# ReLU attention and SiLU-gated FFN with layernorm residuals on eight cores

A Trainium2 kernel in raw Bass for eight cores, and a series of changes to it. Each change is traced through the code, then its result is given.

Each of eight cores takes half the rows of one batch: it normalises the 256 top rows into `Xn`, builds the score matrix `att` on the tensor engine, and multiplies eight row tiles by it, centred except that the first 256 rows of a batch enter as `A_l` times `Xn`. The tiles pass through four slots of `xr`, where the vector engine adds the attention output scaled by `rN`; the sum is spilled to DRAM and its normalised form is transposed into `lnfT`. The FFN then runs in ten blocks: `gu` fills `hdn` slots from `wr`, and `down` multiplies them by `dwb` slots and adds into `acc`. Several buffers lie on the same bytes through `views`, for instance `wr` and `x1r` over `xr`. Every instruction carries a list of semaphore tokens, which `emit` turns into waits on its own engine; those waits alone order the engines and the DMAs.

## The reference

~~~python
import numpy as np
import jax
import jax.numpy as jnp
def _softmax(x, axis=-1):
    return jax.nn.softmax(x, axis=axis)
def _gelu(x):
    return jax.nn.gelu(x, approximate=True)
def _silu(x):
    return jax.nn.silu(x)
def _sigmoid(x):
    return jax.nn.sigmoid(x)
def _layernorm(x, axis=-1, eps=1e-5):
    m = jnp.mean(x, axis=axis, keepdims=True)
    v = jnp.var(x, axis=axis, keepdims=True)
    return (x - m) / jnp.sqrt(v + eps)
def _scatter_add(tgt, idx, src, axis=0):
    return tgt.at[idx].add(src)
def _segment_sum(src, seg, n):
    return jax.ops.segment_sum(src, seg, n)
kernel_name = 'mk_sandwich_d1_jaxref_2048_5f0d7f'
def setup_inputs(seed: int = 0):
    np.random.seed(seed)
    _w = jnp.asarray
    def _L0_attn_setup():
        import jax, jax.numpy as jnp
        import numpy as np
        import math
        D = 256
        N = 2048
        B = 8
        N_PLUS_1 = 2048
        key = jax.random.key(seed)
        k1, k2, k3, k4, k5 = jax.random.split(key, 5)
        scale = 1.0 / math.sqrt(D)
        return {'Z_in': jax.random.normal(k1, (B, D + 1, N), dtype=jnp.float32), 'A_l': jax.random.normal(k2, (D, D), dtype=jnp.float32) * scale, 'r_l': jax.random.normal(k3, (1,), dtype=jnp.float32), 'B_l': jax.random.normal(k4, (D, D), dtype=jnp.float32) * scale, 'C_l': jax.random.normal(k5, (D, D), dtype=jnp.float32) * scale}
    _L0_attn_in = _L0_attn_setup()
    def _L0_ffn_setup():
        import jax, jax.numpy as jnp
        import numpy as np
        HIDDEN = 2048
        INTER = 5632
        B, S = (2, 2048)
        def _ternary(key, shape):
            return jax.random.randint(key, shape, -1, 2).astype(jnp.float32)
        key = jax.random.key(seed)
        ks = jax.random.split(key, 7)
        x = jax.random.normal(ks[0], (B, S, HIDDEN), dtype=jnp.float32)
        gate_w = _ternary(ks[1], (INTER, HIDDEN))
        up_w = _ternary(ks[2], (INTER, HIDDEN))
        down_w = _ternary(ks[3], (HIDDEN, INTER))
        gate_s = jax.random.uniform(ks[4], (INTER,), minval=0.01, maxval=0.1, dtype=jnp.float32)
        up_s = jax.random.uniform(ks[5], (INTER,), minval=0.01, maxval=0.1, dtype=jnp.float32)
        down_s = jax.random.uniform(ks[6], (HIDDEN,), minval=0.01, maxval=0.1, dtype=jnp.float32)
        return {'x': x, 'gate_w': gate_w, 'up_w': up_w, 'down_w': down_w, 'gate_s': gate_s, 'up_s': up_s, 'down_s': down_s}
    _L0_ffn_in = _L0_ffn_setup()
    _d = {
        "L0_attn_Z_in": _L0_attn_in["Z_in"],
        "L0_attn_A_l": _L0_attn_in["A_l"],
        "L0_attn_r_l": _L0_attn_in["r_l"],
        "L0_attn_B_l": _L0_attn_in["B_l"],
        "L0_attn_C_l": _L0_attn_in["C_l"],
        "L0_ffn_gate_w": _L0_ffn_in["gate_w"],
        "L0_ffn_up_w": _L0_ffn_in["up_w"],
        "L0_ffn_down_w": _L0_ffn_in["down_w"],
        "L0_ffn_gate_s": _L0_ffn_in["gate_s"],
        "L0_ffn_up_s": _L0_ffn_in["up_s"],
        "L0_ffn_down_s": _L0_ffn_in["down_s"],
    }
    _x0 = _d["L0_attn_Z_in"]
    _d["L0_attn_Z_in"] = jax.random.normal(jax.random.fold_in(jax.random.key(seed), 1), (4, 2048, 2048), dtype=_x0.dtype)
    del _x0
    return _d
def reference(L0_attn_Z_in, L0_attn_A_l, L0_attn_r_l, L0_attn_B_l, L0_attn_C_l, L0_ffn_gate_w, L0_ffn_up_w, L0_ffn_down_w, L0_ffn_gate_s, L0_ffn_up_s, L0_ffn_down_s):
    def _L0_attn_ref(Z_in, A_l, r_l, B_l, C_l):
        import jax, jax.numpy as jnp
        import numpy as np
        import math
        D = 256
        N = 2048
        B = 8
        N_PLUS_1 = 2048
        X = Z_in[:, :D, :]
        Y = Z_in[:, D:, :]
        U = jnp.einsum('ij,bjn->bin', B_l, X)
        W = jnp.einsum('ij,bjn->bin', C_l, X)
        scores = jnp.einsum('bdn,bdm->bnm', U, W)
        att = jax.nn.relu(scores)
        att = att.at[:, N_PLUS_1 - 1, N_PLUS_1 - 1].set(0.0)
        X_att = jnp.einsum('bdn,bnm->bdm', X, att)
        X_out = X + jnp.einsum('ij,bjm->bim', A_l, X_att)
        Y_out = Y + r_l * jnp.einsum('bdn,bnm->bdm', Y, att)
        return jnp.concatenate([X_out, Y_out], axis=1)
    def _L0_ffn_ref(x, gate_w, up_w, down_w, gate_s, up_s, down_s):
        import jax, jax.numpy as jnp
        import numpy as np
        HIDDEN = 2048
        INTER = 5632
        B, S = (2, 2048)
        def _ternary(key, shape):
            return jax.random.randint(key, shape, -1, 2).astype(jnp.float32)
        b, s, h = x.shape
        xf = x.reshape(b * s, h)
        g = jnp.einsum('th,ih->ti', xf, gate_w) * gate_s
        u = jnp.einsum('th,ih->ti', xf, up_w) * up_s
        hdn = jax.nn.silu(g) * u
        out = jnp.einsum('ti,hi->th', hdn, down_w) * down_s
        return out.reshape(b, s, -1)
    x = L0_attn_Z_in
    x = x + _layernorm(_L0_attn_ref(_layernorm(x, axis=-1), L0_attn_A_l, L0_attn_r_l, L0_attn_B_l, L0_attn_C_l), axis=-1)
    x = x + _layernorm(_L0_ffn_ref(_layernorm(x, axis=-1), L0_ffn_gate_w, L0_ffn_up_w, L0_ffn_down_w, L0_ffn_gate_s, L0_ffn_up_s, L0_ffn_down_s), axis=-1)
    return x
~~~

## The kernel

This version passes the check below.

~~~python
from contextlib import ExitStack
import numpy as np
import ml_dtypes
import concourse.bass as bass
import concourse.mybir as mybir
from concourse.bass_utils import run_bass_kernel_spmd
F32 = mybir.dt.float32
BF16 = mybir.dt.bfloat16
AF = mybir.ActivationFunctionType
ALU = mybir.AluOpType
AX = mybir.AxisListType
P = 128
D = 2048
R = 1024
DT = R // P
NT = D // P
MQ = 512
NQ = D // MQ
J = 256
II = 5632
IT = II // P
HT = D // P
EPS = 1e-5
ORD = [2, 3, 0, 1, 4, 5, 6, 7]
BLKS = [4] * 9 + [8]
BASE = [sum(BLKS[:b]) for b in range(len(BLKS))]
NB = len(BLKS)
WS = 6
HS = 12
DS = 8
C_RL, C_MK, C_OM, C_LM, C_GS, C_US = 0, 1, 9, 17, 18, 62
C_N = 106
ENGS = ("sync", "gpsimd", "scalar", "vector", "tensor")
OWN = {"scalar": "AC", "vector": "DV", "tensor": "PE"}
class Prog:
    def __init__(self, nc, es):
        self.nc, self.es = nc, es
        self.sems, self.count = {}, {}
        self.lists = {e: [] for e in ENGS}
    def bump(self, name, n):
        if name not in self.sems:
            self.sems[name] = self.es.enter_context(self.nc.semaphore(name))
            self.count[name] = 0
        self.count[name] += n
        return (name, self.count[name])
    def put(self, eng, fn, after=(), sem=None, n=1):
        tok = self.bump(sem, n) if sem else None
        self.lists[eng].append((tuple(after), fn, sem, n))
        return tok
    def pe(self, fn, after=(), sig=True):
        return self.put("tensor", fn, after, "PE" if sig else None)
    def dv(self, fn, after=()):
        return self.put("vector", fn, after, "DV")
    def ac(self, fn, after=()):
        return self.put("scalar", fn, after, "AC")
    def dma(self, eng, sem, out, in_, after=()):
        return self.put(eng, lambda e: e.dma_start(out, in_), after, sem, 16)
    def emit(self):
        with self.nc.Block() as blk:
            for ename in ENGS:
                def body(eng, ename=ename):
                    seen = {}
                    for after, fn, sem, n in self.lists[ename]:
                        for tok in after:
                            if tok is None:
                                continue
                            s, v = tok
                            if v > seen.get(s, 0):
                                eng.wait_ge(self.sems[s], v)
                                seen[s] = v
                        if fn is None:
                            continue
                        ins = fn(eng)
                        if sem is not None:
                            ins.then_inc(self.sems[sem], n)
                blk_fn = {"sync": blk.sync, "gpsimd": blk.gpsimd,
                          "scalar": blk.scalar, "vector": blk.vector,
                          "tensor": blk.tensor}[ename]
                blk_fn(body)
def build_nc():
    nc = bass.Bass("TRN2", target_bir_lowering=False)
    t_x = nc.dram_tensor("x", [R, D], F32, kind="ExternalInput")
    t_xtop = nc.dram_tensor("xtop", [J, D], F32, kind="ExternalInput")
    t_bc = nc.dram_tensor("bc", [P, 3, 2, J], F32, kind="ExternalInput")
    t_cpk = nc.dram_tensor("cpk", [P, C_N], F32, kind="ExternalInput")
    t_idm = nc.dram_tensor("idm", [P, 2, P], BF16, kind="ExternalInput")
    t_gu = nc.dram_tensor("gu", [IT, P, 2, D], F32, kind="ExternalInput")
    t_dw = nc.dram_tensor("dw", [II, D], F32, kind="ExternalInput")
    t_ds = nc.dram_tensor("dsr", [P, D], F32, kind="ExternalInput")
    t_y = nc.dram_tensor("y", [R, D], F32, kind="ExternalOutput")
    t_sp = nc.dram_tensor("x1sp", [R, D], F32, kind="Internal")
    es = ExitStack()
    pg = Prog(nc, es)
    glob = ExitStack()
    def sb(name, shape, dtype=F32, stack=glob):
        return stack.enter_context(nc.sbuf_tensor(name, shape, dtype))
    cpk = sb("cpks", [P, C_N])
    idm = sb("idms", [P, 2, P], BF16)
    eps_c = sb("eps_c", [P, 1])
    warm = sb("warm", [P, 1])
    bnx = sb("bnx", [P, 2, 4, 6])
    mvx = sb("mvx", [P, 2, 2])
    lnx = sb("lnx", [P, 2])
    rx = sb("rx", [P, 2])
    bn6 = sb("bn6", [P, 4, 6])
    mv1 = sb("mv1", [P, DT, 2])
    nmu1 = sb("nmu1", [P, DT])
    e1 = sb("e1", [P, DT])
    lnt1 = sb("lnt1", [P, DT])
    sd1 = sb("sd1", [P, DT])
    sS = sb("sS", [P, DT])
    nacc = sb("nacc", [P, DT, NQ])
    sq1 = sb("sq1", [P, DT, 2])
    m1s = sb("m1s", [P, DT])
    q1s = sb("q1s", [P, DT])
    va = sb("va", [P, DT])
    lnA = sb("lnA", [P, DT])
    rN = sb("rN", [P, DT])
    cN = sb("cN", [P, DT])
    s2a = sb("s2a", [P, DT])
    q2a = sb("q2a", [P, DT])
    vb = sb("vb", [P, DT])
    lnB = sb("lnB", [P, DT])
    r2 = sb("r2", [P, DT])
    ng2 = sb("ng2", [P, DT])
    wsum = sb("wsum", [P, DT])
    wsq = sb("wsq", [P, DT])
    vw = sb("vw", [P, DT])
    lnW = sb("lnW", [P, DT])
    rW = sb("rW", [P, DT])
    bW = sb("bW", [P, DT])
    def views(size, *groups):
        out = []
        for group in groups:
            with ExitStack() as s:
                out.append([sb(n, sh, dt, s) for n, sh, dt in group])
        sb(f"hold{nc.sbuf_base}", [P, size // 4])
        return out
    ((lnfT,), (bcb, amixb, gT, _, Xn, V)) = views(
        32768,
        [("lnfT", [P, 2, HT, MQ], BF16)],
        [("bcb", [P, 2, 2, J], BF16), ("amixb", [P, 2, J], BF16),
         ("gT", [P, 2, J], BF16), ("padA", [P, 12288 // 4], F32),
         ("Xn", [P, 2, D], BF16), ("V", [P, 2, D], BF16)])
    ((att,), (acc,)) = views(
        65536, [("att", [P, NT, D], BF16)], [("acc", [P, DT, D], F32)])
    ((xT,), (dwb,)) = views(
        32768, [("xT", [P, DT, NT, P], BF16)], [("dwb", [P, DS, D], BF16)])
    ((_, xr), (wr,), (x1r,)) = views(
        49152,
        [("padB", [P, 16384 // 4], F32), ("xr", [P, 4, D], F32)],
        [("wr", [P, WS, 2, D], BF16)],
        [("x1r", [P, WS, D], F32)])
    ((vp, lc, pc), (stg,), (hdn, sg)) = views(
        28672,
        [("vp", [P, 2, D], F32), ("lc", [P, 2, D], BF16),
         ("pc", [P, D], BF16)],
        [("stg", [P, 3, 2, J], F32)],
        [("hdn", [P, HS, R], BF16), ("sg", [P, 2, MQ], BF16)])
    dsB = x1r[:, 2, :]
    psum = ExitStack()
    ps = psum.enter_context(nc.psum_tensor("ps", [P, 8, MQ], F32))
    def bank16(b):
        return ps[:, b, :].bitcast(BF16)
    T0B, SB, TRB = (0, 1, 2, 3), (4, 5), (6, 7)
    tok_bank = {b: () for b in range(8)}
    xtop_ld = {}
    for half in range(2):
        hs = slice(half * R, (half + 1) * R)
        for jt in range(2):
            xtop_ld[(jt, half)] = pg.dma(
                "sync", f"xt{jt}{half}", xr[:, 2 + jt, hs],
                t_xtop.ap()[jt * P:(jt + 1) * P, hs])
    bc_ld = pg.dma("scalar", "bc", stg[:, :, :, :], t_bc.ap())
    idm_ld = pg.dma("scalar", "idm", idm[:, :, :], t_idm.ap())
    cpk_ld = pg.dma("scalar", "cpk", cpk[:, :], t_cpk.ap())
    x_ld, spill, lnf_done, x1_tok = {}, {}, {}, {}
    xslot = [i % 4 for i in range(DT)]
    def load_x(i, after=()):
        dt = ORD[i]
        x_ld[i] = pg.dma("sync", f"xl{xslot[i]}", xr[:, xslot[i], :],
                         t_x.ap()[dt * P:(dt + 1) * P, :], after)
    load_x(0)
    load_x(1)
    eps_t = pg.dv(lambda e: e.memset(eps_c[:, :], EPS))
    pg.ac(lambda e: e.activation(warm[:, :], eps_c[:, :], AF.Ln,
                                 bias=eps_c[:, :]), [eps_t])
    bc_t = pg.ac(lambda e: e.copy(bcb[:, :, :, :], stg[:, 0:2, :, :]), [bc_ld])
    amx_t = pg.ac(lambda e: e.copy(amixb[:, :, :], stg[:, 2, :, :]), [bc_ld])
    g_t = []
    for kt in range(2):
        for it in range(2):
            t = pg.pe(lambda e, kt=kt, it=it: e.matmul(
                ps[:, TRB[kt], 0:J], bcb[:, 1, it, kt * P:(kt + 1) * P],
                bcb[:, 0, it, :], start=(it == 0), stop=(it == 1)),
                [bc_t], sig=(it == 1))
        g_t.append(pg.ac(lambda e, kt=kt: e.copy(
            gT[:, kt, :], ps[:, TRB[kt], 0:J]), [t]))
        tok_bank[TRB[kt]] = (g_t[-1],)
    for half in range(2):
        for jt in range(2):
            for c in (2 * half, 2 * half + 1):
                t = pg.dv(lambda e, jt=jt, c=c: e.bn_stats(
                    bnx[:, jt, c, :], xr[:, 2 + jt, c * MQ:(c + 1) * MQ]),
                    [xtop_ld[(jt, half)]])
    for jt in range(2):
        t = pg.dv(lambda e, jt=jt: e.bn_aggr(
            mvx[:, jt, :], bnx[:, jt, :, :].rearrange("p a b -> p (a b)")),
            [t])
    t = pg.ac(lambda e: e.activation(lnx[:, :], mvx[:, :, 1], AF.Ln,
                                     bias=eps_c[:, :]), [t])
    t = pg.ac(lambda e: e.activation(rx[:, :], lnx[:, :], AF.Exp,
                                     scale=-0.5), [t])
    xn_t = {}
    for half in range(2):
        hs = slice(half * R, (half + 1) * R)
        for jt in range(2):
            xn_t[(jt, half)] = pg.dv(lambda e, jt=jt, hs=hs: e.tensor_scalar(
                Xn[:, jt, hs], xr[:, 2 + jt, hs], mvx[:, jt, 0:1],
                rx[:, jt:jt + 1], ALU.subtract, ALU.mult), [t])
    load_x(2, [xn_t[(1, 1)]])
    load_x(3, [xn_t[(1, 1)]])
    st_tok, cast_tok, s_tok, e1_tok = {}, {}, {}, {}
    xT_t, pc_free = {}, []
    def prep_stats(i):
        dt, sl = ORD[i], xslot[i]
        for c in range(4):
            t = pg.dv(lambda e, c=c: e.bn_stats(
                bn6[:, c, :], xr[:, sl, c * MQ:(c + 1) * MQ]),
                [x_ld[i], st_tok.get(i - 1)])
        t = pg.dv(lambda e: e.bn_aggr(
            mv1[:, dt, :], bn6[:, :, :].rearrange("p a b -> p (a b)")), [t])
        st_tok[i] = t
        nm = pg.dv(lambda e: e.tensor_scalar_mul(
            nmu1[:, dt:dt + 1], mv1[:, dt, 0:1], -1.0), [t])
        e1_tok[i] = pg.dv(lambda e: e.tensor_scalar(
            e1[:, dt:dt + 1], mv1[:, dt, 1:2], EPS, EPS, ALU.add, ALU.mult),
            [t])
        return nm
    def prep_scale(i):
        dt = ORD[i]
        rl = cpk[:, C_RL:C_RL + 1]
        if dt < 2:
            a = pg.ac(lambda e: e.activation(
                lnt1[:, dt:dt + 1], mv1[:, dt, 1:2], AF.Ln, bias=eps_c[:, :]),
                [st_tok[i]])
            a = pg.ac(lambda e: e.activation(
                sd1[:, dt:dt + 1], lnt1[:, dt:dt + 1], AF.Exp, scale=0.5), [a])
            d = pg.dv(lambda e: e.tensor_tensor(
                sS[:, dt:dt + 1], sd1[:, dt:dt + 1],
                cpk[:, C_OM + dt:C_OM + dt + 1], ALU.mult), [a, cpk_ld])
            s_tok[i] = pg.dv(lambda e: e.scalar_tensor_tensor(
                sS[:, dt:dt + 1], cpk[:, C_MK + dt:C_MK + dt + 1], rl,
                sS[:, dt:dt + 1], ALU.mult, ALU.add), [d])
        else:
            s_tok[i] = pg.dv(lambda e: e.tensor_tensor(
                sS[:, dt:dt + 1], cpk[:, C_MK + dt:C_MK + dt + 1], rl,
                ALU.mult), [cpk_ld])
    def prep_cast(i, nm):
        dt, sl = ORD[i], xslot[i]
        cast_tok[i] = pg.ac(lambda e: e.activation(
            pc[:, :], xr[:, sl, :], AF.Identity, bias=nmu1[:, dt:dt + 1]),
            [nm, *pc_free])
    def evict(eng, out, in_, after):
        if eng == "scalar":
            return pg.ac(lambda e: e.copy(out, in_), after)
        return pg.dv(lambda e: e.tensor_copy(out, in_), after)
    def prep_tr(i):
        dt = ORD[i]
        outs = []
        if dt >= 2:
            for g in range(2):
                bk = TRB[g]
                for k in range(8):
                    nt = g * 8 + k
                    t = pg.pe(lambda e, bk=bk, k=k, nt=nt: e.transpose(
                        bank16(bk)[:, k * P:(k + 1) * P],
                        pc[:, nt * P:(nt + 1) * P], idm[:, 0, :]),
                        [cast_tok[i], idm_ld, *tok_bank[bk]] if k == 0 else (),
                        sig=(k == 7))
                ev = evict(("scalar", "vector")[g],
                           xT[:, dt, g * 8:g * 8 + 8, :],
                           bank16(bk).rearrange("p (k c) -> p k c", c=P), [t])
                tok_bank[bk] = (ev,)
                outs.append(ev)
        else:
            for g in range(4):
                bk = TRB[g % 2]
                for k in range(4):
                    nt = g * 4 + k
                    o = ps[:, bk, k * P:(k + 1) * P]
                    pg.pe(lambda e, o=o, nt=nt: e.matmul(
                        o, pc[:, nt * P:(nt + 1) * P], idm[:, 1, :],
                        start=True, stop=False),
                        [cast_tok[i], idm_ld, amx_t, *tok_bank[bk]]
                        if k == 0 else (), sig=False)
                    for jt in range(2):
                        t = pg.pe(lambda e, o=o, nt=nt, jt=jt: e.matmul(
                            o, Xn[:, jt, nt * P:(nt + 1) * P],
                            amixb[:, jt, dt * P:(dt + 1) * P],
                            start=False, stop=(jt == 1)),
                            sig=(k == 3 and jt == 1))
                ev = evict(("scalar", "vector")[g % 2],
                           xT[:, dt, g * 4:g * 4 + 4, :],
                           ps[:, bk, :].rearrange("p (k c) -> p k c", c=P),
                           [t])
                tok_bank[bk] = (ev,)
                outs.append(ev)
        pc_free[:] = [t]
        xT_t[i] = outs[-2:]
    nm0 = prep_stats(0)
    prep_scale(0)
    v_t = {}
    for q in range(NQ):
        for jt in range(2):
            bk = T0B[(q * 2 + jt) % 4]
            for kt in range(2):
                t = pg.pe(lambda e, q=q, jt=jt, kt=kt, bk=bk: e.matmul(
                    ps[:, bk, :], gT[:, kt, jt * P:(jt + 1) * P],
                    Xn[:, kt, q * MQ:(q + 1) * MQ],
                    start=(kt == 0), stop=(kt == 1)),
                    [g_t[1], xn_t[(1, q // 2)], *tok_bank[bk]]
                    if kt == 0 else (), sig=(kt == 1))
            v_t[(q, jt)] = evict(("scalar", "vector")[jt],
                                 V[:, jt, q * MQ:(q + 1) * MQ], ps[:, bk, :],
                                 [t])
            tok_bank[bk] = (v_t[(q, jt)],)
    prep_cast(0, nm0)
    att_tok = {}
    def score_mm(q, nt):
        bk = SB[nt % 2]
        for jt in range(2):
            t = pg.pe(lambda e, jt=jt: e.matmul(
                ps[:, bk, :], Xn[:, jt, nt * P:(nt + 1) * P],
                V[:, jt, q * MQ:(q + 1) * MQ],
                start=(jt == 0), stop=(jt == 1)),
                [v_t[(q, 0)], v_t[(q, 1)], *tok_bank[bk]] if jt == 0 else (),
                sig=(jt == 1))
        out = att[:, nt, q * MQ:(q + 1) * MQ]
        if nt % 2 == 0:
            r = pg.ac(lambda e: e.activation(out, ps[:, bk, :], AF.Relu), [t])
        else:
            r = pg.dv(lambda e: e.tensor_scalar_max(out, ps[:, bk, :], 0.0),
                      [t])
        tok_bank[bk] = (r,)
        if q == NQ - 1 and nt == NT - 1:
            r = pg.dv(lambda e: e.tensor_scalar(
                att[:, nt, D - 1:D], att[:, nt, D - 1:D],
                cpk[:, C_LM:C_LM + 1], None, ALU.mult), [r, cpk_ld])
        att_tok.setdefault(q, {})[nt % 2] = r
    t0_ctr = [0]
    t0_bank, t0_tok, v_epi = {}, {}, {}
    def t0_mm(i, q, nt):
        dt = ORD[i]
        if nt == 0:
            t0_bank[(i, q)] = T0B[t0_ctr[0] % 4]
            t0_ctr[0] += 1
        bk = t0_bank[(i, q)]
        t = pg.pe(lambda e: e.matmul(
            ps[:, bk, :], xT[:, dt, nt, :], att[:, nt, q * MQ:(q + 1) * MQ],
            start=(nt == 0), stop=(nt == NT - 1)),
            [*xT_t[i], *att_tok[q].values(), *tok_bank[bk]] if nt == 0 else (),
            sig=(nt == NT - 1))
        if nt == NT - 1:
            t0_tok[(i, q)] = t
    def epi(i, q):
        dt, bk, sl = ORD[i], t0_bank[(i, q)], xslot[i]
        qs = slice(q * MQ, (q + 1) * MQ)
        v_epi[(i, q)] = pg.dv(lambda e: e.scalar_tensor_tensor(
            vp[:, i % 2, qs], ps[:, bk, :], sS[:, dt:dt + 1], xr[:, sl, qs],
            ALU.mult, ALU.add, accum_out=nacc[:, dt, q:q + 1]),
            [t0_tok[(i, q)], s_tok[i], x1_tok.get(i - 2)])
        tok_bank[bk] = (v_epi[(i, q)],)
    sq1_t, ra_t, sqb_t, ltr_t, lnfT_t = {}, {}, {}, {}, {}
    def square1(i, half):
        dt = ORD[i]
        hs = slice(half * R, (half + 1) * R)
        sq1_t[i] = pg.ac(lambda e: e.activation(
            lc[:, i % 2, hs], vp[:, i % 2, hs], AF.Square,
            accum_out=sq1[:, dt, half:half + 1]),
            [v_epi[(i, 2 * half + 1)], ltr_t.get(i - 2), sq1_t.get(i)])
    def norm_a_dv(i):
        dt = ORD[i]
        c = slice(dt, dt + 1)
        a = pg.dv(lambda e: e.reduce_sum(m1s[:, c], nacc[:, dt, :], AX.X),
                  [v_epi[(i, 3)]])
        a = pg.dv(lambda e: e.scalar_tensor_tensor(
            va[:, c], m1s[:, c], -1.0 / (D * D), m1s[:, c],
            ALU.mult, ALU.mult), [a])
        b = pg.dv(lambda e: e.reduce_sum(q1s[:, c], sq1[:, dt, :], AX.X),
                  [sq1_t[i]])
        ra_t[i] = pg.dv(lambda e: e.scalar_tensor_tensor(
            va[:, c], q1s[:, c], 1.0 / D, va[:, c], ALU.mult, ALU.add),
            [a, b])
    def norm_a_ac(i):
        dt = ORD[i]
        c = slice(dt, dt + 1)
        a = pg.ac(lambda e: e.activation(
            lnA[:, c], va[:, c], AF.Ln, bias=e1[:, c]), [ra_t[i], e1_tok[i]])
        ra_t[i] = pg.ac(lambda e: e.activation(
            rN[:, c], lnA[:, c], AF.Exp, scale=-0.5), [a])
    cn_t = {}
    def x1(i):
        dt, sl = ORD[i], xslot[i]
        c = slice(dt, dt + 1)
        x1_tok[i] = pg.dv(lambda e: e.scalar_tensor_tensor(
            xr[:, sl, :], vp[:, i % 2, :], rN[:, c], xr[:, sl, :],
            ALU.mult, ALU.add, accum_out=s2a[:, c]),
            [ra_t[i], sq1_t[i]])
        spill[i] = pg.dma("sync", f"sp{i}",
                          t_sp.ap()[dt * P:(dt + 1) * P, :], xr[:, sl, :],
                          [x1_tok[i]])
    def square2(i):
        dt, sl = ORD[i], xslot[i]
        sqb_t[i] = pg.ac(lambda e: e.activation(
            lc[:, i % 2, :], xr[:, sl, :], AF.Square,
            accum_out=q2a[:, dt:dt + 1]), [x1_tok[i], sq1_t[i]])
    def norm_b_dv(i):
        dt = ORD[i]
        c = slice(dt, dt + 1)
        a = pg.dv(lambda e: e.scalar_tensor_tensor(
            vb[:, c], s2a[:, c], -1.0 / (D * D), s2a[:, c],
            ALU.mult, ALU.mult), [x1_tok[i]])
        cn_t[i] = pg.dv(lambda e: e.scalar_tensor_tensor(
            cN[:, c], m1s[:, c], -1.0 / D, rN[:, c], ALU.mult, ALU.mult),
            [ra_t[i]])
        sqb_t[i] = pg.dv(lambda e: e.scalar_tensor_tensor(
            vb[:, c], q2a[:, c], 1.0 / D, vb[:, c], ALU.mult, ALU.add),
            [a, sqb_t[i]])
    def norm_b_ac(i):
        dt, sl = ORD[i], xslot[i]
        c = slice(dt, dt + 1)
        a = pg.ac(lambda e: e.activation(
            lnB[:, c], vb[:, c], AF.Ln, bias=eps_c[:, :]), [sqb_t[i]])
        a = pg.ac(lambda e: e.activation(
            r2[:, c], lnB[:, c], AF.Exp, scale=-0.5), [a])
        b = pg.dv(lambda e: e.scalar_tensor_tensor(
            ng2[:, c], s2a[:, c], -1.0 / D, r2[:, c], ALU.mult, ALU.mult),
            [a])
        lnf_done[i] = pg.ac(lambda e: e.activation(
            lc[:, i % 2, :], xr[:, sl, :], AF.Identity, scale=r2[:, c],
            bias=ng2[:, c]), [b])
    def ltr(i):
        dt = ORD[i]
        for g in range(2):
            bk = TRB[g]
            for k in range(8):
                ht = g * 8 + k
                t = pg.pe(lambda e, bk=bk, k=k, ht=ht: e.transpose(
                    bank16(bk)[:, k * P:(k + 1) * P],
                    lc[:, i % 2, ht * P:(ht + 1) * P], idm[:, 0, :]),
                    [lnf_done[i], *tok_bank[bk]] if k == 0 else (),
                    sig=(k == 7))
            o = (dt % 4) * P
            ev = evict(("scalar", "vector")[g],
                       lnfT[:, dt // 4, g * 8:g * 8 + 8, o:o + P],
                       bank16(bk).rearrange("p (k c) -> p k c", c=P), [t])
            tok_bank[bk] = (ev,)
            lnfT_t.setdefault(dt // 4, {})[g] = ev
        ltr_t[i] = t
    w_ld, dw_ld, w_free = {}, {}, {}
    def load_w(gi, after=()):
        s = gi % WS
        w_ld[gi] = pg.dma("gpsimd", f"w{s}", wr[:, s, :, :],
                          t_gu.ap()[gi], after)
    def load_dw(gi, after=()):
        s = gi % DS
        dw_ld[gi] = pg.dma("gpsimd", f"d{s}", dwb[:, s, :],
                           t_dw.ap()[gi * P:(gi + 1) * P, :], after)
    for nt in range(NT):
        score_mm(0, nt)
    prep_tr(0)
    nm = prep_stats(1)
    prep_scale(1)
    prep_cast(1, nm)
    for nt in range(NT):
        score_mm(1, nt)
        t0_mm(0, 0, nt)
    epi(0, 0)
    prep_tr(1)
    nm = prep_stats(2)
    prep_cast(2, nm)
    prep_scale(2)
    for nt in range(NT):
        score_mm(2, nt)
        t0_mm(0, 1, nt)
        t0_mm(1, 0, nt)
    epi(0, 1)
    epi(1, 0)
    square1(0, 0)
    prep_tr(2)
    load_w(0, [x_ld[3]])
    load_w(1, [x_ld[3]])
    for nt in range(NT):
        score_mm(3, nt)
        t0_mm(0, 2, nt)
        t0_mm(1, 1, nt)
    epi(0, 2)
    epi(1, 1)
    square1(1, 0)
    nm = prep_stats(3)
    prep_cast(3, nm)
    prep_scale(3)
    def t0(i, q):
        for nt in range(NT):
            t0_mm(i, q, nt)
        epi(i, q)
    t0(0, 3)
    square1(0, 1)
    norm_a_dv(0)
    norm_a_ac(0)
    x1(0)
    square2(0)
    t0(1, 2)
    prep_tr(3)
    norm_b_dv(0)
    norm_b_ac(0)
    t0(1, 3)
    square1(1, 1)
    load_x(4, [spill[0], lnf_done[0]])
    for i in range(2, DT):
        p = i - 1
        norm_a_dv(p)
        norm_a_ac(p)
        x1(p)
        square2(p)
        t0(i, 0)
        if i + 2 < DT:
            nm = prep_stats(i + 2)
            prep_scale(i + 2)
        t0(i, 1)
        ltr(i - 2)
        norm_b_dv(p)
        if i + 2 < DT:
            prep_cast(i + 2, nm)
        norm_b_ac(p)
        if i + 3 < DT:
            load_x(i + 3, [spill[p], lnf_done[p]])
        square1(i, 0)
        t0(i, 2)
        if i + 2 < DT:
            prep_tr(i + 2)
        t0(i, 3)
        square1(i, 1)
        if i == 5:
            for gi in range(4):
                load_dw(gi, [t0_tok[(3, 3)]])
    units = [[] for _ in range(NB)]
    units[0] = [(li, h) for h in range(2) for li in range(4)]
    for b in range(1, NB):
        units[b] = [(li, h) for li in range(BLKS[b]) for h in range(2)]
    units[-1][-4:] = [(6, 0), (7, 0), (6, 1), (7, 1)]
    UB0 = ((4, 5), (0, 1))
    UB = ((4, 5), (6, 7))
    sl_t, hd_t, hd_last, gu_last = {}, {}, {}, {}
    acc_t, un = {}, [0]
    def gu(b, u, li, h):
        gi = BASE[b] + li
        s, n = gi % WS, un[0]
        un[0] += 1
        gb, ub = (UB0 if b == 0 else UB)[u % 2]
        for ht in range(HT):
            t = pg.pe(lambda e, ht=ht: e.matmul(
                ps[:, gb, :], wr[:, s, 0, ht * P:(ht + 1) * P],
                lnfT[:, h, ht, :], start=(ht == 0), stop=(ht == HT - 1)),
                [w_ld[gi], *lnfT_t[h].values(), *tok_bank[gb]]
                if ht == 0 else (), sig=(ht == HT - 1))
        sl_t[n] = pg.ac(lambda e: e.activation(
            sg[:, n % 2, :], ps[:, gb, :], AF.Silu,
            scale=cpk[:, C_GS + gi:C_GS + gi + 1]),
            [t, hd_t.get(n - 2), *(pc_free if n < 2 else ())])
        tok_bank[gb] = (sl_t[n],)
        for ht in range(HT):
            t = pg.pe(lambda e, ht=ht: e.matmul(
                ps[:, ub, :], wr[:, s, 1, ht * P:(ht + 1) * P],
                lnfT[:, h, ht, :], start=(ht == 0), stop=(ht == HT - 1)),
                [*tok_bank[ub]] if ht == 0 else (), sig=(ht == HT - 1))
        w_free[gi] = t
        hs = gi % HS
        if gi < 4:
            free = [x1_tok[6]]
        elif gi < 8:
            free = [x1_tok[7]]
        elif gi < 12:
            free = [ltr_t[6], ltr_t[7]]
        else:
            free = [hd_last[gi - HS]]
        hd_t[n] = pg.dv(lambda e: e.scalar_tensor_tensor(
            hdn[:, hs, h * MQ:(h + 1) * MQ], ps[:, ub, :],
            cpk[:, C_US + gi:C_US + gi + 1], sg[:, n % 2, :],
            ALU.mult, ALU.mult), [t, sl_t[n], *free])
        tok_bank[ub] = (hd_t[n],)
        gu_last[(b, h)] = hd_t[n]
    def down(b, tt, banks, hc_outer=False):
        nb = BLKS[b]
        order = ([(li, hc) for hc in range(4) for li in range(nb)] if hc_outer
                 else [(li, hc) for li in range(nb) for hc in range(4)])
        for k, (li, hc) in enumerate(order):
            gi = BASE[b] + li
            first, last = k == 0, k == len(order) - 1
            w = []
            if first:
                w = [gu_last[(b, tt // 4)],
                     *(t for bk in banks for t in tok_bank[bk])]
            if tt == 0:
                w.append(dw_ld[gi])
            t = pg.pe(lambda e, gi=gi, li=li, hc=hc: e.matmul(
                ps[:, banks[hc], :],
                hdn[:, gi % HS, tt * P:(tt + 1) * P],
                dwb[:, gi % DS, hc * MQ:(hc + 1) * MQ],
                start=(li == 0), stop=(li == nb - 1)), w, sig=last)
        if tt == DT - 1:
            for li in range(nb):
                hd_last[BASE[b] + li] = t
        src = ps[:, banks[0]:banks[0] + 4, :]
        dst = acc[:, tt, :].rearrange("p (a b) -> p a b", b=MQ)
        if b == 0:
            acc_t[tt] = pg.dv(lambda e: e.tensor_copy(dst, src), [t])
        else:
            acc_t[tt] = pg.dv(lambda e: e.tensor_tensor(
                dst, dst, src, ALU.add), [t, acc_t[tt]])
        for bk in banks:
            tok_bank[bk] = (acc_t[tt],)
    last = DT - 1
    gu(0, 0, *units[0][0])
    norm_a_dv(last)
    norm_a_ac(last)
    x1(last)
    square2(last)
    ltr(last - 1)
    gu(0, 1, *units[0][1])
    norm_b_dv(last)
    norm_b_ac(last)
    for gi, i in ((2, 4), (3, 5), (4, 6), (5, 7)):
        load_w(gi, [spill[i], lnf_done[i]])
    gu(0, 2, *units[0][2])
    ltr(last)
    gu(0, 3, *units[0][3])
    for u in range(4, 8):
        gu(0, u, *units[0][u])
    next_w, next_dw = [WS], [4]
    def more_w():
        gi = next_w[0]
        if gi < IT and gi - WS in w_free:
            load_w(gi, [w_free[gi - WS]])
            next_w[0] += 1
    def more_dw():
        gi = next_dw[0]
        if gi < IT and (gi < DS or gi - DS in hd_last):
            load_dw(gi, [t0_tok[(7, 3)]] if gi < DS else [hd_last[gi - DS]])
            next_dw[0] += 1
    for _ in range(4):
        more_w()
        more_dw()
    fin = {}
    for b in range(1, NB):
        for u, (li, h) in enumerate(units[b]):
            gu(b, u, li, h)
            if u < 8:
                down(b - 1, u, (0, 1, 2, 3))
            if u == 7:
                more_dw()
            if h == 1:
                more_w()
                if u != 7:
                    more_dw()
        for _ in range(4):
            more_dw()
    x1_ld = {}
    x1_at = [3, 4, 5, 0, 1, 3, 4, 5]
    inv = {dt: i for i, dt in enumerate(ORD)}
    ds_ld = pg.dma("sync", "dsb", dsB, t_ds.ap(), [w_free[38]])
    def load_x1(tt, after):
        x1_ld[tt] = pg.dma("sync", f"xo{x1_at[tt]}", x1r[:, x1_at[tt], :],
                           t_sp.ap()[tt * P:(tt + 1) * P, :],
                           [spill[inv[tt]], after])
    for tt, gi in enumerate((39, 40, 41, 42, 43)):
        load_x1(tt, w_free[gi])
    b = NB - 1
    fin_t, w_t, rw_t, nrm_t, sqw_t, out_t = {}, {}, {}, {}, {}, {}
    junk = lnfT[:, 0, 0:4, :].rearrange("p a b -> p (a b)")
    def tail_a(tt):
        w_t[tt] = pg.dv(lambda e: e.scalar_tensor_tensor(
            acc[:, tt, :], acc[:, tt, :], 1.0, dsB, ALU.mult, ALU.mult,
            accum_out=wsum[:, tt:tt + 1]), [acc_t[tt], ds_ld])
        sqw_t[tt] = pg.ac(lambda e: e.activation(
            junk, acc[:, tt, :], AF.Square, accum_out=wsq[:, tt:tt + 1]),
            [w_t[tt], sqw_t.get(tt - 1), w_free[IT - 1]])
    def tail_b(tt):
        c = slice(tt, tt + 1)
        a = pg.dv(lambda e: e.scalar_tensor_tensor(
            vw[:, c], wsum[:, c], -1.0 / (D * D), wsum[:, c],
            ALU.mult, ALU.mult), [w_t[tt]])
        a = pg.dv(lambda e: e.scalar_tensor_tensor(
            vw[:, c], wsq[:, c], 1.0 / D, vw[:, c], ALU.mult, ALU.add),
            [a, sqw_t[tt]])
        a = pg.ac(lambda e: e.activation(
            lnW[:, c], vw[:, c], AF.Ln, bias=eps_c[:, :]), [a])
        a = pg.ac(lambda e: e.activation(
            rW[:, c], lnW[:, c], AF.Exp, scale=-0.5), [a])
        d = pg.dv(lambda e: e.scalar_tensor_tensor(
            bW[:, c], wsum[:, c], -1.0 / D, rW[:, c], ALU.mult, ALU.mult),
            [a])
        d = pg.dv(lambda e: e.tensor_tensor(
            bW[:, c], bW[:, c], cN[:, c], ALU.add), [d, cn_t[inv[tt]]])
        nrm_t[tt] = d
    def tail_c(tt, parts):
        c = slice(tt, tt + 1)
        n = D // parts
        for k in range(parts):
            ks = slice(k * n, (k + 1) * n)
            a = pg.ac(lambda e, ks=ks: e.activation(
                acc[:, tt, ks], acc[:, tt, ks], AF.Identity,
                scale=rW[:, c], bias=bW[:, c]), [nrm_t[tt]])
            d = pg.dv(lambda e, ks=ks: e.tensor_tensor(
                acc[:, tt, ks], acc[:, tt, ks], x1r[:, x1_at[tt], ks],
                ALU.add), [a, x1_ld[tt]])
            out_t[(tt, k)] = pg.dma(
                "sync", f"y{k}", t_y.ap()[tt * P:(tt + 1) * P, ks],
                acc[:, tt, ks], [d])
        fin[tt] = d
        if tt < 3:
            load_x1(tt + 5, d)
    for tt in range(DT):
        down(b, tt, (0, 1, 2, 3) if tt % 2 == 0 else (4, 5, 6, 7), True)
        tail_a(tt)
        if tt >= 1:
            tail_c(tt - 1, 1)
        tail_b(tt)
    tail_c(DT - 1, 4)
    pg.put("sync", None, [(f"y{k}", pg.count[f"y{k}"]) for k in range(4)])
    pg.emit()
    psum.close()
    glob.close()
    es.close()
    return nc
def kernel(L0_attn_Z_in, L0_attn_A_l, L0_attn_r_l, L0_attn_B_l, L0_attn_C_l,
           L0_ffn_gate_w, L0_ffn_up_w, L0_ffn_down_w, L0_ffn_gate_s,
           L0_ffn_up_s, L0_ffn_down_s):
    f32 = np.float32
    Z = np.asarray(L0_attn_Z_in, dtype=f32)
    A_l = np.asarray(L0_attn_A_l, dtype=f32)
    r_l = np.asarray(L0_attn_r_l, dtype=f32)
    B_l = np.asarray(L0_attn_B_l, dtype=f32)
    C_l = np.asarray(L0_attn_C_l, dtype=f32)
    gate_w = np.asarray(L0_ffn_gate_w, dtype=f32)
    up_w = np.asarray(L0_ffn_up_w, dtype=f32)
    down_w = np.asarray(L0_ffn_down_w, dtype=f32)
    gate_s = np.asarray(L0_ffn_gate_s, dtype=f32)
    up_s = np.asarray(L0_ffn_up_s, dtype=f32)
    down_s = np.asarray(L0_ffn_down_s, dtype=f32)
    def pack_w(w):
        return w.T.reshape(HT, P, IT, P).transpose(2, 1, 0, 3).reshape(
            IT, P, D)
    def two(m):
        return m.reshape(2, P, J).transpose(1, 0, 2)
    gu = np.ascontiguousarray(
        np.stack([pack_w(gate_w), pack_w(up_w)], axis=2))
    dw = np.ascontiguousarray(down_w.T)
    ds = np.ascontiguousarray(np.broadcast_to(down_s.reshape(1, D), (P, D)))
    eye = np.eye(P, dtype=f32)
    nc = build_nc()
    in_maps = []
    for c in range(8):
        b, h = c // 2, c % 2
        xr = np.ascontiguousarray(Z[b, h * R:(h + 1) * R, :])
        xtop = np.ascontiguousarray(Z[b, :J, :])
        amix = A_l.T if h == 0 else np.zeros((J, J), f32)
        bc = np.ascontiguousarray(
            np.stack([two(B_l), two(C_l), two(amix)], axis=1))
        cpk = np.zeros((P, C_N), f32)
        cpk[:, C_RL] = r_l[0]
        cpk[:, C_MK:C_MK + DT] = 1.0
        if h == 0:
            cpk[:, C_MK:C_MK + 2] = 0.0
            cpk[:, C_OM:C_OM + 2] = 1.0
        cpk[:, C_LM] = 1.0
        cpk[P - 1, C_LM] = 0.0
        cpk[:, C_GS:C_GS + IT] = gate_s.reshape(IT, P).T
        cpk[:, C_US:C_US + IT] = up_s.reshape(IT, P).T
        idm = np.stack([eye, eye * (0.0 if h == 0 else 1.0)], axis=1)
        in_maps.append({
            "x": xr, "xtop": xtop, "bc": bc, "cpk": cpk,
            "idm": np.ascontiguousarray(idm).astype(ml_dtypes.bfloat16),
            "gu": gu, "dw": dw, "dsr": ds,
        })
    res = run_bass_kernel_spmd(nc, in_maps, core_ids=list(range(8)))
    out = np.empty((4, D, D), f32)
    for c in range(8):
        b, h = c // 2, c % 2
        out[b, h * R:(h + 1) * R, :] = res.results[c]["y"]
    return out
~~~

## The check

Each version is built for the chip and then run in the instruction-level simulator with its race detector on. The run must end, and the outputs must be finite and agree with the reference within bounds. A version can fail by a data race (a PSUM bank conflict among them), a semaphore race, a deadlock, NaN or inf, wrong values, a read of memory that it has not written, or a refusal by the build. The simulator fills memory that was never written with NaN and refuses most reads of bytes that still belong to an earlier tile.

## Change 1, to the kernel above

~~~diff
--- before.py
+++ after.py
@@ -175,7 +175,7 @@
     idm_ld = pg.dma("scalar", "idm", idm[:, :, :], t_idm.ap())
     cpk_ld = pg.dma("scalar", "cpk", cpk[:, :], t_cpk.ap())
     x_ld, spill, lnf_done, x1_tok = {}, {}, {}, {}
-    xslot = [i % 4 for i in range(DT)]
+    xslot = [(i + 2) % 4 for i in range(DT)]
     def load_x(i, after=()):
         dt = ORD[i]
         x_ld[i] = pg.dma("sync", f"xl{xslot[i]}", xr[:, xslot[i], :],
~~~

The change shifts `xslot` by two, so row tiles 0 and 1 go to slots 2 and 3 of `xr`, and tiles 2 and 3 to slots 0 and 1. Two things are to be checked: whether each `load_x` writes its slot only after the `xtop` data there has been read, and whether each late `load_w` waits for the row tile whose `xr` slot its `wr` slot overlays.

The four `xtop` loads write `xr[:, 2 + jt, hs]`, slots 2 and 3, for the `bn_stats` and `Xn` instructions. `load_x(0)` and `load_x(1)` come next on the sync queue with `after=()`. Under `(i + 2) % 4` tile 0 has slot 2 and tile 1 slot 3, so `load_x(0)` writes all 2048 columns of slot 2 without waiting for `xt00`, `xt01` or any reader. The Trainium skill's page "DMA: Bandwidth & Descriptors" states that DMAs on one queue start in order but their writes are not ordered; only a wait on the completion semaphore orders them. Two unordered DMAs therefore write each column of slot 2.

At the second place, `padB` takes 16384 bytes, which is two `wr` slots of 8192, so `wr` slot 2 lies on `xr` slot 0. Now `xslot[6]` is 0 and `xslot[4]` is 2, yet the pair `(2, 4)` makes `load_w(2)` wait for tile 4 while tile 6 holds those bytes.

That second fault is reached late in the row-tile loop. The clash in slot 2 sits at the head of the sync queue and comes first.

Verdict: it fails with a data race.

Result: the version failed with a data race.

~~~text
RaceCondition: Single-core race (core 0)
WRITE(xr) without proper synchronization with prior op WRITE(xr) that updates xt00 to 16, but this WRITE only waited on xt00 >= 0. Both are SDMA packets (numbered per (queue, engine) ring, over the whole run, in the order their producers registered them): prior is packets on HWDGE queue of SP (qSPDynamicHW) engines 0,1,2,3,4,5,6,7,8,9,10,11,12,13,14,15 (#0 on engine 0); current is packets on HWDGE queue of SP (qSPDynamicHW) engines 0,1,2,3,4,5,6,7,8,9,10,11,12,13,14,15 (#4 on engine 0): same ring (engine 0), but no packet from #0 up to (not including) #4 carries DMB or WB, and a bit on the lat [cut]
[cut]
~~~

## Change 2, to the kernel above

~~~diff
--- before.py
+++ after.py
@@ -728,7 +728,7 @@
             tail_c(tt - 1, 1)
         tail_b(tt)
     tail_c(DT - 1, 4)
-    pg.put("sync", None, [(f"y{k}", pg.count[f"y{k}"]) for k in range(4)])
+    pg.put("sync", None, list(out_t.values()))
     pg.emit()
     psum.close()
     glob.close()
~~~

The change makes the closing wait on the sync queue use every token stored in `out_t` instead of the final counts of `y0` to `y3`. Two things are to be checked: whether the tokens in `out_t` include the full count of each of the four semaphores, and whether the intermediate waits on `y0`, which several stores share, are sound.

`tail_c(tt, 1)` for `tt` 0 to 6 puts one store each on `y0`, giving tokens 16 to 112. `tail_c(DT - 1, 4)` adds 128 on `y0` and 16 on each of `y1`, `y2` and `y3`. All eleven are in `out_t`, so the full counts are included.

`emit` writes a wait for every value above the last one seen, so sync now waits for `y0` at 16, 32, 48 and on to 128. By the Trainium skill's page "DMA: Bandwidth & Descriptors", an increment lands only after every earlier write of its DMA engine. `load_x1(tt + 5, d)` follows stores 0, 1 and 2, and the last stores wait behind a vector add that waited for `x1_ld[7]`; so 48 is already secured.

Nothing secures 64. Store 3 and the later `y0` stores can all be in flight, and 16 increments from any mix of them satisfy the wait, so it does not identify its store. A chip would not be harmed, since the wait for 128 needs all eight stores; the semaphore rule is broken all the same.

Verdict: it fails with a semaphore race.

Result: the version failed with a semaphore race.

~~~text
SemaphoreRace: SP (I-127) waits for semaphore $142 y0 >= 64, which can be met by SP (I-109) (incremented it to 64) and also by SP (I-117) (incremented it to 128): on hardware the wait may pass after either.
~~~

## Change 3, to the kernel above

~~~diff
--- before.py
+++ after.py
@@ -169,7 +169,7 @@
         hs = slice(half * R, (half + 1) * R)
         for jt in range(2):
             xtop_ld[(jt, half)] = pg.dma(
-                "sync", f"xt{jt}{half}", xr[:, 2 + jt, hs],
+                "sync", f"xt{jt}{half}", xr[:, jt, hs],
                 t_xtop.ap()[jt * P:(jt + 1) * P, hs])
     bc_ld = pg.dma("scalar", "bc", stg[:, :, :, :], t_bc.ap())
     idm_ld = pg.dma("scalar", "idm", idm[:, :, :], t_idm.ap())
~~~

The change makes the four `xtop` loads write slots 0 and 1 of `xr` instead of slots 2 and 3. Two things are to be checked: whether `load_x(0)` and `load_x(1)` are ordered against the `xtop` loads wherever they share a slot, and whether the `bn_stats` and `Xn` instructions read the slots that the `xtop` loads fill.

The `xtop` loads now write slots 0 and 1. `xslot` is `i % 4`, so `load_x(0)` and `load_x(1)` write those same slots, next on the sync queue and with `after=()`. They wait for none of `xt00`, `xt10`, `xt01` and `xt11`, so each column of slots 0 and 1 has two unordered writers. That is one fault.

At the second place the readers are unchanged: `bn_stats` takes `xr[:, 2 + jt, c * MQ:(c + 1) * MQ]` and the `Xn` instructions take `xr[:, 2 + jt, hs]`, slots 2 and 3. Those slots are first written by `load_x(2, [xn_t[(1, 1)]])` and `load_x(3, [xn_t[(1, 1)]])`. Their token belongs to the last `Xn` instruction, which through `t` follows every `bn_stats`. The first `bn_stats` waits only for `xtop_ld[(0, 0)]` and then reads 512 columns of slot 2 that nothing has written.

This read has no data in any order of events. It needs only the first transfer of the sync queue, while the clashing `load_x(0)` is the fifth, so it is met first.

Verdict: it reads memory that it has not written, or goes out of bounds.

Result: the version read memory that it had not written, or went out of bounds.

~~~text
RuntimeError: Attempt to read data for sbuf tensor xr (id: 56) accessed memory that's uninitialized
~~~

## Change 4, to the kernel above

~~~diff
--- before.py
+++ after.py
@@ -216,7 +216,7 @@
         hs = slice(half * R, (half + 1) * R)
         for jt in range(2):
             xn_t[(jt, half)] = pg.dv(lambda e, jt=jt, hs=hs: e.tensor_scalar(
-                Xn[:, jt, hs], xr[:, 2 + jt, hs], mvx[:, jt, 0:1],
+                Xn[:, jt, hs], xr[:, jt, hs], mvx[:, jt, 0:1],
                 rx[:, jt:jt + 1], ALU.subtract, ALU.mult), [t])
     load_x(2, [xn_t[(1, 1)]])
     load_x(3, [xn_t[(1, 1)]])
~~~

The change makes the instructions that write `Xn` take their input from slots 0 and 1 of `xr` instead of slots 2 and 3. Two things are to be checked: whether the slots read hold the `xtop` rows whose statistics are in `mvx` and `rx`, and whether the token `t` orders these reads after the DMA that fills those slots.

The `xtop` loads fill `xr[:, 2 + jt, hs]`, slots 2 and 3, and `bn_stats` reads those slots to make `mvx` and `rx`. Slots 0 and 1 are filled by `load_x(0)` and `load_x(1)`, since `xslot` is `i % 4`. They hold row tiles `ORD[0]` = 2 and `ORD[1]` = 3 of `x`. The `Xn` instructions would thus scale rows 256 to 511 of the core's half with the statistics of other rows, which is a wrong value even when the data is there.

The token `t` is the scalar engine's `Exp` into `rx`. Behind it stand the `Ln`, the `bn_aggr` pair and the `bn_stats`, whose waits are on `xt00`, `xt10`, `xt01` and `xt11`. None of these waits on `xl0` or `xl1`; the vector queue first waits on `x_ld[0]` in `prep_stats(0)`, which is queued later.

So the first `Xn` instruction reads columns 0 to 1023 of slot 0 while `load_x(0)` may still be writing them. That unordered read comes long before any output that the wrong rows would spoil.

Verdict: it fails with a data race.

Result: the version failed with a data race.

~~~text
RaceCondition: Single-core race (core 0)
READ(xr) without proper synchronization with prior op WRITE(xr) that updates xl0 to 16, but this READ only waited on xl0 >= 0. The prior op is SDMA packets on HWDGE queue of SP (qSPDynamicHW) engines 0,1,2,3,4,5,6,7,8,9,10,11,12,13,14,15 (#4 on engine 0).
Prior Instruction I-50 :  SP DMACopy out=[dt.float32@xr_set:[[8192, 128], [1, 2048]]] in=[dt.float32@x_set+524288:[[2048, 128], [1, 2048]]] queue=qSPDynamicHW mode=Copy oob_is_err=True cce_op=AluOpType.bypass single_packet=False ant_dge_precooked=True  update:S[xl0]+=16
[cut]
~~~

## Change 5, to the kernel above

~~~diff
--- before.py
+++ after.py
@@ -169,13 +169,13 @@
         hs = slice(half * R, (half + 1) * R)
         for jt in range(2):
             xtop_ld[(jt, half)] = pg.dma(
-                "sync", f"xt{jt}{half}", xr[:, 2 + jt, hs],
+                "sync", f"xt{jt}{half}", xr[:, jt, hs],
                 t_xtop.ap()[jt * P:(jt + 1) * P, hs])
     bc_ld = pg.dma("scalar", "bc", stg[:, :, :, :], t_bc.ap())
     idm_ld = pg.dma("scalar", "idm", idm[:, :, :], t_idm.ap())
     cpk_ld = pg.dma("scalar", "cpk", cpk[:, :], t_cpk.ap())
     x_ld, spill, lnf_done, x1_tok = {}, {}, {}, {}
-    xslot = [i % 4 for i in range(DT)]
+    xslot = [(i + 2) % 4 for i in range(DT)]
     def load_x(i, after=()):
         dt = ORD[i]
         x_ld[i] = pg.dma("sync", f"xl{xslot[i]}", xr[:, xslot[i], :],
@@ -201,7 +201,7 @@
         for jt in range(2):
             for c in (2 * half, 2 * half + 1):
                 t = pg.dv(lambda e, jt=jt, c=c: e.bn_stats(
-                    bnx[:, jt, c, :], xr[:, 2 + jt, c * MQ:(c + 1) * MQ]),
+                    bnx[:, jt, c, :], xr[:, jt, c * MQ:(c + 1) * MQ]),
                     [xtop_ld[(jt, half)]])
     for jt in range(2):
         t = pg.dv(lambda e, jt=jt: e.bn_aggr(
@@ -216,7 +216,7 @@
         hs = slice(half * R, (half + 1) * R)
         for jt in range(2):
             xn_t[(jt, half)] = pg.dv(lambda e, jt=jt, hs=hs: e.tensor_scalar(
-                Xn[:, jt, hs], xr[:, 2 + jt, hs], mvx[:, jt, 0:1],
+                Xn[:, jt, hs], xr[:, jt, hs], mvx[:, jt, 0:1],
                 rx[:, jt:jt + 1], ALU.subtract, ALU.mult), [t])
     load_x(2, [xn_t[(1, 1)]])
     load_x(3, [xn_t[(1, 1)]])
@@ -458,7 +458,7 @@
             tok_bank[bk] = (ev,)
             lnfT_t.setdefault(dt // 4, {})[g] = ev
         ltr_t[i] = t
-    w_ld, dw_ld, w_free = {}, {}, {}
+    w_ld, dw_ld, w_free, d_done = {}, {}, {}, {}
     def load_w(gi, after=()):
         s = gi % WS
         w_ld[gi] = pg.dma("gpsimd", f"w{s}", wr[:, s, :, :],
@@ -609,9 +609,9 @@
                 hdn[:, gi % HS, tt * P:(tt + 1) * P],
                 dwb[:, gi % DS, hc * MQ:(hc + 1) * MQ],
                 start=(li == 0), stop=(li == nb - 1)), w, sig=last)
-        if tt == DT - 1:
-            for li in range(nb):
-                hd_last[BASE[b] + li] = t
+        d_done[b] = t
+        for li in range(nb):
+            hd_last[BASE[b] + li] = t
         src = ps[:, banks[0]:banks[0] + 4, :]
         dst = acc[:, tt, :].rearrange("p (a b) -> p a b", b=MQ)
         if b == 0:
@@ -728,7 +728,7 @@
             tail_c(tt - 1, 1)
         tail_b(tt)
     tail_c(DT - 1, 4)
-    pg.put("sync", None, [(f"y{k}", pg.count[f"y{k}"]) for k in range(4)])
+    pg.put("sync", None, list(out_t.values()))
     pg.emit()
     psum.close()
     glob.close()
~~~

The change swaps the `xr` slots of `xtop` and the row tiles, records `hd_last` and an added `d_done` on every `down` call, and ends by waiting on `out_t`. Two things are to be checked: whether each late `load_w` waits for the row tile whose `xr` slot it overlays, and whether `more_dw` reloads a `dwb` slot only after its last `down` read.

`padB` is 16384 bytes and a `wr` slot 8192, so `wr` slots 2 to 5 lie on `xr` slots 0 to 3. With `(i + 2) % 4`, tiles 4, 5, 6 and 7 sit in `xr` slots 2, 3, 0 and 1. The pairs `((2, 4), (3, 5), (4, 6), (5, 7))` are unchanged, so `load_w(2)` writes the bytes of `xr` slot 0 after `spill[4]` and `lnf_done[4]`, while tile 6 is the one living there.

`lnf_done[4]` is queued in pass `i` = 5, and the `load_dw` calls ahead on the gpsimd queue need only `t0_tok[(3, 3)]`. Tile 6 is already in slot 0 by then, and `epi(6, q)` in pass 6 and `x1(6)` in pass 7 still read it without waiting for `w2`. The weights of `load_w(2)` take over those bytes before tile 6 is finished.

At the second place, `hd_last[0]` is set by `down(0, 1)` when `more_dw` queues `load_dw(8)`, although `down(0, 2)` to `down(0, 7)` still read `dwb` slot 0. That fault and the intermediate `y0` waits lie in the FFN and the tail, behind tile 6.

Verdict: it reads memory that it has not written, or goes out of bounds.

Result: the version read memory that it had not written, or went out of bounds.

~~~text
RuntimeError: Attempt to read data for sbuf tensor xr (id: 56) accessed memory that's potentially conflicting with
  - wr (line 96, 
~~~

## Change 6, to the kernel above

~~~diff
--- before.py
+++ after.py
@@ -458,7 +458,7 @@
             tok_bank[bk] = (ev,)
             lnfT_t.setdefault(dt // 4, {})[g] = ev
         ltr_t[i] = t
-    w_ld, dw_ld, w_free = {}, {}, {}
+    w_ld, dw_ld, w_free, d_done = {}, {}, {}, {}
     def load_w(gi, after=()):
         s = gi % WS
         w_ld[gi] = pg.dma("gpsimd", f"w{s}", wr[:, s, :, :],
@@ -609,9 +609,9 @@
                 hdn[:, gi % HS, tt * P:(tt + 1) * P],
                 dwb[:, gi % DS, hc * MQ:(hc + 1) * MQ],
                 start=(li == 0), stop=(li == nb - 1)), w, sig=last)
-        if tt == DT - 1:
-            for li in range(nb):
-                hd_last[BASE[b] + li] = t
+        d_done[b] = t
+        for li in range(nb):
+            hd_last[BASE[b] + li] = t
         src = ps[:, banks[0]:banks[0] + 4, :]
         dst = acc[:, tt, :].rearrange("p (a b) -> p a b", b=MQ)
         if b == 0:
@@ -728,7 +728,7 @@
             tail_c(tt - 1, 1)
         tail_b(tt)
     tail_c(DT - 1, 4)
-    pg.put("sync", None, [(f"y{k}", pg.count[f"y{k}"]) for k in range(4)])
+    pg.put("sync", None, list(out_t.values()))
     pg.emit()
     psum.close()
     glob.close()
~~~

The change updates `hd_last` and a new `d_done` on every call of `down` instead of only the last row tile, and makes the closing wait use the tokens in `out_t`. Two things are to be checked: whether `out_t` covers the full counts of `y0` to `y3`, and whether the `hd_last` token that `more_dw` takes follows the last read of that `dwb` slot.

`out_t` holds `y0` tokens 16 to 128 in steps of 16 and one token of 16 for each of `y1`, `y2` and `y3`, so the full counts are covered. The intermediate `y0` waits are a fault of their own, because several stores in flight can supply the increments that one of them counts. They stand at the very end of the sync queue.

For the second place, `next_dw` is 8 when block 1 begins. In block 1, unit 0 is `(0, 0)` and after `gu` calls only `down(0, 0)`; unit 1 is `(0, 1)`, which calls `down(0, 1)` and then `more_dw`. Now `hd_last[0]` already exists and carries the last matmul of `down(0, 1)`. `load_dw(8, ...)` is queued with that token and writes `dwb` slot 8 % 8 = 0.

`down(0, 2)` to `down(0, 7)` still read `dwb[:, 0, :]` for `gi` = 0, and only `tt == 0` appends `dw_ld[gi]`, a wait for 16 on `d0`. The first matmul of `down(0, 2)` is unordered against the reload, many blocks before the tail.

Verdict: it fails with a data race.

Result: the version failed with a data race.

~~~text
RaceCondition: Single-core race (core 0)
READ(dwb) without proper synchronization with prior op WRITE(dwb) that updates d0 to 32, but this READ only waited on d0 >= 16. The prior op is SDMA packets on SWDGE queue 0 (qPoolDynamic) engines 0,1,2,3,4,5,6,7,8,9,10,11,12,13,14,15 (#19 on engine 0).
Prior Instruction I-172 :  PL DMACopy out=[dt.bfloat16@dwb_set:[[16384, 128], [1, 2048]]] in=[dt.float32@dw_set+2097152:[[2048, 128], [1, 2048]]] queue=qPoolDynamic mode=Copy oob_is_err=True cce_op=AluOpType.bypass single_packet=False ant_dge_precooked=False  update:S[d0]+=16
Current Instruction I-3452 :  PE Matmult out=[dt.float32@ps_set:[[4096, 128], [1, 512]]] in=[dt.bfloat16@dwb_set:[[16384, 128], [1, 512]], dt.bfloat16@hdn_set+256:[[12288, 128], [1, 128]]] start_tensor_calc=True stop_tensor_calc=False tile_size=(128, 128) tile_position=(0, 0) 
~~~

## Change 7, to the kernel above

~~~diff
--- before.py
+++ after.py
@@ -169,13 +169,13 @@
         hs = slice(half * R, (half + 1) * R)
         for jt in range(2):
             xtop_ld[(jt, half)] = pg.dma(
-                "sync", f"xt{jt}{half}", xr[:, 2 + jt, hs],
+                "sync", f"xt{jt}{half}", xr[:, jt, hs],
                 t_xtop.ap()[jt * P:(jt + 1) * P, hs])
     bc_ld = pg.dma("scalar", "bc", stg[:, :, :, :], t_bc.ap())
     idm_ld = pg.dma("scalar", "idm", idm[:, :, :], t_idm.ap())
     cpk_ld = pg.dma("scalar", "cpk", cpk[:, :], t_cpk.ap())
     x_ld, spill, lnf_done, x1_tok = {}, {}, {}, {}
-    xslot = [i % 4 for i in range(DT)]
+    xslot = [(i + 2) % 4 for i in range(DT)]
     def load_x(i, after=()):
         dt = ORD[i]
         x_ld[i] = pg.dma("sync", f"xl{xslot[i]}", xr[:, xslot[i], :],
@@ -201,7 +201,7 @@
         for jt in range(2):
             for c in (2 * half, 2 * half + 1):
                 t = pg.dv(lambda e, jt=jt, c=c: e.bn_stats(
-                    bnx[:, jt, c, :], xr[:, 2 + jt, c * MQ:(c + 1) * MQ]),
+                    bnx[:, jt, c, :], xr[:, jt, c * MQ:(c + 1) * MQ]),
                     [xtop_ld[(jt, half)]])
     for jt in range(2):
         t = pg.dv(lambda e, jt=jt: e.bn_aggr(
@@ -458,7 +458,7 @@
             tok_bank[bk] = (ev,)
             lnfT_t.setdefault(dt // 4, {})[g] = ev
         ltr_t[i] = t
-    w_ld, dw_ld, w_free = {}, {}, {}
+    w_ld, dw_ld, w_free, d_done = {}, {}, {}, {}
     def load_w(gi, after=()):
         s = gi % WS
         w_ld[gi] = pg.dma("gpsimd", f"w{s}", wr[:, s, :, :],
@@ -609,9 +609,9 @@
                 hdn[:, gi % HS, tt * P:(tt + 1) * P],
                 dwb[:, gi % DS, hc * MQ:(hc + 1) * MQ],
                 start=(li == 0), stop=(li == nb - 1)), w, sig=last)
-        if tt == DT - 1:
-            for li in range(nb):
-                hd_last[BASE[b] + li] = t
+        d_done[b] = t
+        for li in range(nb):
+            hd_last[BASE[b] + li] = t
         src = ps[:, banks[0]:banks[0] + 4, :]
         dst = acc[:, tt, :].rearrange("p (a b) -> p a b", b=MQ)
         if b == 0:
@@ -728,7 +728,7 @@
             tail_c(tt - 1, 1)
         tail_b(tt)
     tail_c(DT - 1, 4)
-    pg.put("sync", None, [(f"y{k}", pg.count[f"y{k}"]) for k in range(4)])
+    pg.put("sync", None, list(out_t.values()))
     pg.emit()
     psum.close()
     glob.close()
~~~

The change moves `xtop` and its `bn_stats` reads to `xr` slots 0 and 1, shifts `xslot` by two, records `hd_last` and an added `d_done` on every `down` call, and ends by waiting on `out_t`. Two things are to be checked: whether the `Xn` instructions read the slots holding `xtop`, and whether `more_dw` reloads a `dwb` slot only after its last `down` read.

The `xtop` rows now lie in slots 0 and 1, and `bn_stats` reads `xr[:, jt, c * MQ:(c + 1) * MQ]` there. The `Xn` instructions keep `xr[:, 2 + jt, hs]`, slots 2 and 3. With `(i + 2) % 4` those are the targets of `load_x(0)` and `load_x(1)`, row tiles 2 and 3 of `x`. The `Xn` instructions wait for `t`, which reaches back over `rx`, `lnx`, `mvx` and `bnx` to the four `xtop` loads and to no `xl` semaphore. The vector queue first waits for `x_ld[0]` in `prep_stats(0)`, queued later. So the first `Xn` instruction reads columns 0 to 1023 of slot 2 while `load_x(0)` may be writing them, and they are not the rows measured.

At the second place, `more_dw` after `down(0, 1)` finds `hd_last[0]` set and queues `load_dw(8)` into `dwb` slot 0, which `down(0, 2)` to `down(0, 7)` still read. The pair `(2, 4)` also lets `load_w(2)` overwrite tile 6 in `xr` slot 0. Both come after the whole score phase, which needs `Xn`, so the unordered read is met first.

Verdict: it fails with a data race.

Result: the version failed with a data race.

~~~text
RaceCondition: Single-core race (core 0)
READ(xr) without proper synchronization with prior op WRITE(xr) that updates xl2 to 16, but this READ only waited on xl2 >= 0. The prior op is SDMA packets on HWDGE queue of SP (qSPDynamicHW) engines 0,1,2,3,4,5,6,7,8,9,10,11,12,13,14,15 (#4 on engine 0).
Prior Instruction I-50 :  SP DMACopy out=[dt.float32@xr_set+4096:[[8192, 128], [1, 2048]]] in=[dt.float32@x_set+524288:[[2048, 128], [1, 2048]]] queue=qSPDynamicHW mode=Copy oob_is_err=True cce_op=AluOpType.bypass single_packet=False ant_dge_precooked=True  update:S[xl2]+=16
[cut]
~~~

## Change 8, to the kernel above

~~~diff
--- before.py
+++ after.py
@@ -458,7 +458,7 @@
             tok_bank[bk] = (ev,)
             lnfT_t.setdefault(dt // 4, {})[g] = ev
         ltr_t[i] = t
-    w_ld, dw_ld, w_free = {}, {}, {}
+    w_ld, dw_ld, w_free, d_done = {}, {}, {}, {}
     def load_w(gi, after=()):
         s = gi % WS
         w_ld[gi] = pg.dma("gpsimd", f"w{s}", wr[:, s, :, :],
@@ -609,9 +609,9 @@
                 hdn[:, gi % HS, tt * P:(tt + 1) * P],
                 dwb[:, gi % DS, hc * MQ:(hc + 1) * MQ],
                 start=(li == 0), stop=(li == nb - 1)), w, sig=last)
-        if tt == DT - 1:
-            for li in range(nb):
-                hd_last[BASE[b] + li] = t
+        d_done[b] = t
+        for li in range(nb):
+            hd_last[BASE[b] + li] = t
         src = ps[:, banks[0]:banks[0] + 4, :]
         dst = acc[:, tt, :].rearrange("p (a b) -> p a b", b=MQ)
         if b == 0:
~~~

The change makes `down` store its last matmul token in `hd_last` and in a new dictionary `d_done` for every row tile, not only the last one. Two things are to be checked: whether `gu` overwrites an `hdn` slot only after all eight row tiles have read it, and whether `more_dw` queues a reload of a `dwb` slot behind that slot's last reader.

For `gi` of 12 and above, `gu` writes an `hdn` slot after `hd_last[gi - HS]`. Block 3 starts at `gi` = 12 and takes `hd_last[0]`. All eight `down(0, u)` calls were queued in block 1, so the entry already holds the token of `down(0, 7)`. In the last block, `gi` 36 to 43 look up 24 to 31, blocks 6 and 7, whose eight calls are also queued by then. The `hdn` place holds.

For `dwb`, `next_dw` is 8 on entering block 1. Unit 0 is `(0, 0)` and queues `down(0, 0)`. Unit 1 is `(0, 1)`: it queues `down(0, 1)` and, as `h == 1`, calls `more_dw`. The test `gi - DS in hd_last` already succeeds for 0, and the token is that of `down(0, 1)`. `load_dw(8)` therefore overwrites slot 0 once `down(0, 1)` is done.

`down(0, 2)` to `down(0, 7)` still read `dwb[:, 0, :]`. Only `tt == 0` waits for `dw_ld[gi]`, count 16 on `d0`, so the first matmul of `down(0, 2)` reads slot 0 unordered against the reload that brings `d0` to 32.

Verdict: it fails with a data race.

Result: the version failed with a data race.

~~~text
RaceCondition: Single-core race (core 0)
READ(dwb) without proper synchronization with prior op WRITE(dwb) that updates d0 to 32, but this READ only waited on d0 >= 16. The prior op is SDMA packets on SWDGE queue 0 (qPoolDynamic) engines 0,1,2,3,4,5,6,7,8,9,10,11,12,13,14,15 (#19 on engine 0).
Prior Instruction I-165 :  PL DMACopy out=[dt.bfloat16@dwb_set:[[16384, 128], [1, 2048]]] in=[dt.float32@dw_set+2097152:[[2048, 128], [1, 2048]]] queue=qPoolDynamic mode=Copy oob_is_err=True cce_op=AluOpType.bypass single_packet=False ant_dge_precooked=False  update:S[d0]+=16
Current Instruction I-3445 :  PE Matmult out=[dt.float32@ps_set:[[4096, 128], [1, 512]]] in=[dt.bfloat16@dwb_set:[[16384, 128], [1, 512]], dt.bfloat16@hdn_set+256:[[12288, 128], [1, 128]]] start_tensor_calc=True stop_tensor_calc=False tile_size=(128, 128) tile_position=(0, 0) 
~~~
